# A change to a kernel

A Trainium2 kernel in raw Bass. Each change is traced through the code before it is run; then its result is given, and at the end why.

## The inputs

From the reference program:

~~~python
kernel_name = 'mk_conv_seq_d2_conv_nchw256_r4_1c3e29'
~~~

The reference program's inputs, by name, type and shape:

~~~text
x: float32 [32, 64, 16, 16]
L0_conv_gamma: float32 [64]
L0_conv_beta: float32 [64]
L1_conv_tm1_w: float32 [4, 64, 3, 3]
L1_conv_tm1_b: float32 [4]
L1_conv_tr1_w: float32 [2, 64, 3, 3]
L1_conv_tr1_b: float32 [2]
L1_conv_dcn1_w: float32 [64, 64, 3, 3]
L1_conv_bn1_g: float32 [64]
L1_conv_bn1_b: float32 [64]
L1_conv_tm2_w: float32 [4, 64, 3, 3]
L1_conv_tm2_b: float32 [4]
L1_conv_tr2_w: float32 [2, 64, 3, 3]
L1_conv_tr2_b: float32 [2]
L1_conv_dcn2_w: float32 [64, 64, 3, 3]
L1_conv_bn2_g: float32 [64]
L1_conv_bn2_b: float32 [64]
~~~

## The kernel

This version passes the check below. Parts that the changes do not touch are left out, as marked.

~~~python
from contextlib import ExitStack
from itertools import accumulate
import concourse.bass as bass
from concourse import mybir
F32 = mybir.dt.float32
F16 = mybir.dt.float16
U32 = mybir.dt.uint32
ALU = mybir.AluOpType
ACT = mybir.ActivationFunctionType
P = 128
B, C, H, W = 32, 64, 16, 16
HW = H * W
PAIRS = B // 2
TAPS = 9
HALVES = HW // P
ROWS_PER_CHUNK = P // W
PH, PW = H + 2, W + 2
OFFS = 6
TILE_COLS = 32
TAP_ROWS = 2 * OFFS
ROW_STEP = 10
TAP_ROW = [4 + k for k in range(TAPS)]
CENTRE = TAPS // 2
WC_COLS = (TAPS - 1) * TAP_ROWS + TILE_COLS
SP_TAPS = (4, 1, 7, 3)
POOL_TAPS = (0, 2, 5, 6, 8)
EPS = 1e-5
X_CHUNKS = 4
CHUNK_PAIRS = PAIRS // X_CHUNKS
GROUP = 2
JOIN_PAIRS = (1, 2, 2, 2, 2, 2, 2, 2, 1)
JOINS = [slice(sum(JOIN_PAIRS[:j]), sum(JOIN_PAIRS[:j + 1])) for j in range(len(JOIN_PAIRS))]
BLOCK_TAPS = 3
BLOCKS = TAPS // BLOCK_TAPS
ACT_TAPS = 2
ROW_CODES, COL_CODES, COARSE, REST = slice(0, 8), slice(8, 24), slice(24, 28), slice(28, 32)
FEATS = 32
BLOCK_ROWS = BLOCK_TAPS * FEATS
BLOCK_COLS = BLOCK_TAPS * C
SLOTS = 4
SLICES = HW // C
SLICE_BLOCKS = BLOCKS * SLICES
SPOTS = SLICE_BLOCKS * BLOCK_TAPS
PLACES = 4 * SPOTS
SLICE_PLACES = PLACES // SLICES
PLACE_SCALE = 32.0
ROUND_TO_EVEN_PLACE = PLACE_SCALE * 1.5 * 2.0 ** 24
ROUND_TO_QUARTER = 1.5 * 2.0 ** 21
WEIGHT_UNIT = 2.0 / PLACE_SCALE ** 2
FEAT_OPS = 15
FEAT_OP_NEEDS = {2: 1, 3: 2, 4: 2, 5: 2, 6: 3, 7: 6, 8: 5, 9: 7, 10: 5, 11: 9, 12: 8, 13: 8, 14: 11, 15: 14}
FIRST_OPS, NEXT_OPS = range(1, 8), range(8, FEAT_OPS + 1)
PIXEL_ROWS = (slice(0, 3), slice(P - 3, P))
BN_OPS = 7
CONST_SIZES = dict(ident=P, fold=P, combine=2 * SLICE_PLACES, combine_taps=SLICE_PLACES, combine_pixels=SLICE_PLACES, iota=C, edges=2)
CONST_ENDS = list(accumulate(CONST_SIZES.values()))
CONSTS = {name: (end - size, end) for (name, size), end in zip(CONST_SIZES.items(), CONST_ENDS)}
CONST_COLS = CONST_ENDS[-1]
CODES = 16
CONST16_COLS = 3 * P + CODES
def wait(eng, sem, value):
    if isinstance(value, int) and value <= 0:
        return
    eng.wait_ge(sem, value)
def for_pairs(eng, first, body):
    body(first, 0, 0)
    body(first + 1, 1, 1)
    with eng.Fori(1, PAIRS // 2 - 2) as i:
        body(2 * i + first, 0, None)
        body(2 * i + first + 1, 1, None)
    for t in range(PAIRS - 4, PAIRS):
        body(first + t, t % 2, t)
def program(nc, x, consts, consts16, conv_w, conv_b, dcn_w, vecs, out):
    x_dram = x.rearrange("(t i) c h w -> (i c) t (h w)", i=2)
    out_dram = out.rearrange("(t i) c h w -> (i c) t (h w)", i=2)
    with ExitStack() as ctx:
        def sb(name, shape, dt=F32):
            return ctx.enter_context(nc.sbuf_tensor(name, shape, dt))
        def ps(name, shape, dt=F32):
            return ctx.enter_context(nc.psum_tensor(name, shape, dt))
        def sem(name):
            return ctx.enter_context(nc.semaphore(name))
        xs = sb("xs", [P, PAIRS, HW])
        raw = sb("raw", [P, PAIRS, HW])
        cst = sb("cst", [P, CONST_COLS])
# ... lines 86 to 106 left out
        S = sb("S", [P, 2, HALVES, BLOCK_TAPS, 2 * HW])
        Z = sb("Z", [P, 2, 2, HALVES, BLOCK_COLS])
        lower_sums = sb("lower_sums", [P, HW])
        sums = sb("sums", [P, 2, PAIRS])
        rinv = sb("rinv", [P, PAIRS])
        squares = sb("squares", [P, PAIRS, 2])
        gram_sb = sb("gram_sb", [P, C])
        neg_cos = sb("neg_cos", [P, C])
        top8 = sb("top8", [P, 8])
        top8_at = sb("top8_at", [P, 8], U32)
        partner = sb("partner", [P, 1])
        pick = sb("pick", [P, P])
        pick_t = sb("pick_t", [P, P])
        gmean = sb("gmean", [P, 2, PAIRS])
        gvar = sb("gvar", [P, PAIRS])
# ... lines 122 to 125 left out
        bmv = sb("bmv", [P, 2])
# ... lines 127 to 134 left out
        build_ps = ps("build_ps", [P, BLOCK_TAPS, 512])
        z_ps = ps("z_ps", [P, 2, 512])
        acc_ps = ps("acc_ps", [P, 2, 512])
        side_ps = ps("side_ps", [P, 2, HW])
        ident = cst[:, CONSTS["ident"][0]:CONSTS["ident"][1]]
        fold = cst[:, CONSTS["fold"][0]:CONSTS["fold"][1]]
        combine = cst[:, CONSTS["combine"][0]:CONSTS["combine"][1]]
        combine_taps = cst[:, CONSTS["combine_taps"][0]:CONSTS["combine_taps"][1]]
        combine_pixels = cst[:, CONSTS["combine_pixels"][0]:CONSTS["combine_pixels"][1]]
        edges = cst[:, CONSTS["edges"][0]:CONSTS["edges"][1]]
# ... lines 145 to 147 left out
        iota = cst[:, CONSTS["iota"][0]:CONSTS["iota"][1]]
        taken = feats[:, :, 0:BLOCK_TAPS, :]
        place_ps = side_ps[:, 1, 0:PLACES].rearrange("p (n s k) -> p n s k", s=SLICES, k=4 * BLOCK_TAPS)
        halves = (slice(0, C), slice(C, P))
        xn = raw
        xn_t = S[:, 0, 0, :, :]
        x_in = [sem(f"x_in{i}") for i in range(X_CHUNKS)]
        ident_in = sem("ident_in")
        consts_in = sem("consts_in")
# ... lines 157 to 159 left out
        cleared = sem("cleared")
        stat_step = sem("stat_step")
        sums_ready = sem("sums_ready")
        rinv_step = sem("rinv_step")
        norms = sem("norms")
        setup_dve = sem("setup_dve")
        xn_by_act = sem("xn_by_act")
        xn_by_dve = sem("xn_by_dve")
        xn_turned = sem("xn_turned")
        xn_t_ready = sem("xn_t_ready")
        gram_step = sem("gram_step")
        gstd_ready = sem("gstd_ready")
        norm0_ready = sem("norm0_ready")
# ... lines 173 to 207 left out
        bn_folded = sem("bn_folded")
# ... lines 209 to 215 left out
        def by_taps(T, layer):
            return T - 1 - 2 * layer
        def turned(T):
            return 16 * (T + 1)
        turned_ps = (acc_ps[:, 0, 0:2 * P], acc_ps[:, 1, 0:2 * P])
        def move_taps(eng, taps, shifted):
            for k in taps:
                by = (k // 3 - 1) * W + k % 3 - 1
                rows = slice(TAP_ROW[k], TAP_ROW[k] + (TAP_ROWS - 1) * ROW_STEP + 1, ROW_STEP)
                eng.dma_start(moved[rows, max(0, -by):HW - max(0, by)],
                              conv_sb[rows, max(0, by):HW + min(0, by)]).then_inc(shifted, 16)
        @block.sync
        def _(sp):
            for g in range(X_CHUNKS):
                chunk = slice(g * CHUNK_PAIRS, (g + 1) * CHUNK_PAIRS)
                sp.dma_start(xs[:, chunk, :], x_dram[:, chunk, :]).then_inc(x_in[g], 16)
                if g == 0:
                    sp.dma_start(ident, consts[:, 0:CONSTS["fold"][0]]).then_inc(ident_in, 16)
            sp.wait_ge(x_in[X_CHUNKS - 2], 16)
            sp.dma_start(cst[:, CONSTS["fold"][0]:CONST_COLS], consts[:, CONSTS["fold"][0]:CONST_COLS]).then_inc(consts_in, 16)
            sp.dma_start(cst16[:, :], consts16).then_inc(consts16_in, 16)
            def shift(T, layer, after_places=False):
                sp.wait_ge(masked, by_taps(T, layer))
                sp.sem_inc(turn_gate, 1)
                if after_places:
                    sp.wait_ge(places_done, T)
                move_taps(sp, SP_TAPS, shifted_by_sp)
            def turn_feats(T, parity, first_slice=0):
                sp.wait_ge(feat_step, FEAT_OPS * (T + 1))
                sp.sem_inc(turn_gate, 1)
                wait(sp, built, BLOCKS * (T - 1))
                sp.sem_inc(turn_gate, 1)
                sp.dma_start_transpose(feat_rows[:, parity, first_slice:, :],
                                       feats[:, first_slice:, :, :].rearrange("p n j f -> p (n j f)")).then_inc(feats_turned, 16)
            sp.wait_ge(cleared, 8)
            for rows in PIXEL_ROWS:
                sp.dma_start(moved[rows, :], consts[rows, CONST_COLS:CONST_COLS + HW]).then_inc(pixels_in, 16)
            for layer in range(2):
                first = PAIRS * layer
                turn_feats(first, 0, SLICES)
                shift(first + 2, layer)
                turn_feats(first + 1, 1)
                def body(T, parity, index):
                    if index is None or index < PAIRS - 3:
                        shift(T + 3, layer, index == 0)
                    if index is None or index < PAIRS - 2:
                        turn_feats(T + 2, parity)
                for t in range(PAIRS):
                    body(first + t, t % 2, t)
            for j, pairs in enumerate(JOINS):
                sp.wait_ge(rectified, j + 1)
                sp.dma_start(out_dram[:, pairs, :], raw[:, pairs, :]).then_inc(stored, 16)
            sp.wait_ge(stored, 16 * len(JOINS))
        @block.gpsimd
        def _(pool):
            pool.memset(bc[:, :], 0.0).then_inc(cleared, 1)
            pool.memset(bc_centre[:, :], 0.0).then_inc(cleared, 1)
            pool.memset(pick[:, :], 0.0).then_inc(cleared, 1)
            pool.memset(xpad[0][:, :, :], 0.0).then_inc(cleared, 1)
            pool.memset(xpad[1][:, :, :], 0.0).then_inc(cleared, 1)
            pool.memset(minus2[:, :], -2.0).then_inc(cleared, 1)
            pool.memset(moved[:, :], 0.0).then_inc(cleared, 1)
            pool.memset(feats[:, :, :, :].rearrange("p n j f -> p (n j f)"), 0.0).then_inc(cleared, 1)
            pool.wait_ge(cleared, 2)
            pool.dma_start(wc[:, :, :], conv_w).then_inc(weights_in, 16)
            for i in range(2):
                rows = slice(i * C, (i + 1) * C)
                pool.dma_start(vec[rows, :], vecs).then_inc(weights_in, 16)
                at = TAP_ROW[CENTRE] + i * OFFS * ROW_STEP
                pool.dma_start(bc_centre[at:at + (OFFS - 1) * ROW_STEP + 1:ROW_STEP, :], conv_b).then_inc(weights_in, 16)
                pool.dma_start(bc[i * OFFS:(i + 1) * OFFS, :], conv_b).then_inc(weights_in, 16)
            pool.wait_ge(x_in[X_CHUNKS - 2], 16)
            for i in range(2):
                rows = slice(i * C, (i + 1) * C)
                pool.dma_start(wz[rows, :, 0, :], dcn_w).then_inc(weights_in, 16)
            pool.wait_ge(consts_in, 16)
            pool.wait_ge(weights_in, 16 * 9)
            by_block = wz[:, :, :, :].rearrange("p l h (b t) -> p l h b t", b=BLOCKS)
            act_cols, dve_cols = slice(0, ACT_TAPS * C), slice(ACT_TAPS * C, BLOCK_COLS)
            for layer in range(2):
                pool.tensor_copy(by_block[:, layer, 1, :, act_cols], by_block[:, layer, 0, :, act_cols]).then_inc(wz_ready, 1)
                pool.tensor_scalar(by_block[:, layer, 1, :, dve_cols], by_block[:, layer, 0, :, dve_cols], -1.0, None,
                                   ALU.mult).then_inc(wz_ready, 1)
            def shift(T, layer, after_places=False):
                pool.wait_ge(conv_copied, T + 1)
                pool.sem_inc(mask_gate, 1)
                columns = conv_sb[:, :].rearrange("p (h w) -> p h w", w=W)[:, :, 0:W:W - 1]
                pool.tensor_tensor(columns, columns, edges.unsqueeze(1).broadcast_to([P, H, 2]), ALU.mult).then_inc(masked, 1)
                pool.wait_ge(masked, by_taps(T, layer))
                pool.sem_inc(mask_gate, 1)
                if after_places:
                    pool.wait_ge(places_done, T)
                move_taps(pool, POOL_TAPS, shifted_by_pool)
            def flatten(T, parity):
                wait(pool, padded, T + 1)
                pool.wait_ge(padded_by_dve, T // PAIRS + 1)
                wait(pool, z_done, BLOCKS * (T - 1))
                pool.sem_inc(pool_gate, 1)
                pool.tensor_copy(xflat[parity][:, :].rearrange("p (h w) -> p h w", w=W),
                                 xpad[parity][:, 1:H + 1, 1:W + 1]).then_inc(flattened, 1)
            for layer in range(2):
                first = PAIRS * layer
                if layer == 1:
                    pool.wait_ge(padded, PAIRS)
                    for t in range(PAIRS):
                        pool.tensor_scalar(xs[:, t, :], xs[:, t, :], scale0[:, t:t + 1], shift0[:, t:t + 1],
                                           ALU.mult, ALU.add).then_inc(residual, 1)
                flatten(first, 0)
                flatten(first + 1, 1)
                shift(first + 2, layer)
                def body(T, parity, index):
                    if index == 0:
                        flatten(T + 2, parity)
                    if index < PAIRS - 3:
                        shift(T + 3, layer, index == 0)
                    if 0 < index < PAIRS - 2:
                        flatten(T + 2, parity)
                for t in range(PAIRS):
                    body(first + t, t % 2, t)
        @block.scalar
        def _(act):
            def copy_turned(j):
                act.wait_ge(xn_turned, j + 1)
                if j >= 2:
                    act.wait_ge(gram_step, j - 1)
                act.activation(xn_t[:, j % 2, :], build_ps[:, j % 2, :], ACT.Copy).then_inc(xn_t_ready, 1)
            def norm(g):
                chunk = slice(g * CHUNK_PAIRS, (g + 1) * CHUNK_PAIRS)
                act.wait_ge(stat_step, 4 * (g + 1))
                act.activation(rinv[:, chunk], sums[:, 1, chunk], ACT.Sqrt).then_inc(norms, 1)
            norm(0)
            for g in range(X_CHUNKS - 1):
                act.wait_ge(rinv_step, 2 * (g + 1))
                for t in (g * CHUNK_PAIRS + 2, g * CHUNK_PAIRS + 3):
                    act.activation(xn[:, t, :], xs[:, t, :], ACT.Copy, scale=rinv[:, t:t + 1]).then_inc(xn_by_act, 1)
                norm(g + 1)
                copy_turned(2 * g)
                copy_turned(2 * g + 1)
            copy_turned(PAIRS // 2 - 2)
            copy_turned(PAIRS // 2 - 1)
            act.wait_ge(setup_dve, 12)
            act.activation(gstd[:, :], gvar[:, :], ACT.Sqrt).then_inc(gstd_ready, 1)
            def pad(T, parity, t, layer, lines=H):
                wait(act, conv_done, T - 1)
                wait(act, flattened, T - 1)
                inner = xpad[parity][:, 1:lines + 1, 1:W + 1]
                if layer == 0:
                    act.activation(inner, xs[:, t, 0:lines * W].rearrange("p (h w) -> p h w", w=W), ACT.Identity,
                                   bias=shift0[:, bass.ds(t, 1)], scale=scale0[:, bass.ds(t, 1)]).then_inc(padded, 1)
                else:
                    act.activation(inner, raw[:, t, 0:lines * W].rearrange("p (h w) -> p h w", w=W), ACT.Relu,
                                   bias=bshift[:, 0:1], scale=bscale[:, 0:1]).then_inc(padded, 1)
            def copy_conv(T, layer, bank):
                wait(act, conv_done, T + 1)
                wait(act, places_done, T)
                if bank == 1:
                    for n, copied in ((0, conv_half), (1, conv_copied)):
                        act.activation(conv_sb[:, n * P:(n + 1) * P], acc_ps[:, 1, n * P:(n + 1) * P], ACT.Identity,
                                       bias=bc[:, layer:layer + 1]).then_inc(copied, 1)
                    return
                act.activation(conv_sb[:, :], acc_ps[:, 0, 0:HW], ACT.Identity, bias=bc[:, layer:layer + 1]).then_inc(conv_copied, 1)
            def copy_taps(T, layer, after_shift=False):
                wait(act, conv_done, T + 1)
                if after_shift:
                    wait(act, shifted_by_sp, 16 * len(SP_TAPS) * by_taps(T - 1, layer))
                    wait(act, shifted_by_pool, 16 * len(POOL_TAPS) * by_taps(T - 1, layer))
                else:
                    wait(act, places_done, T)
                act.activation(conv_sb[:, :], side_ps[:, 0, :], ACT.Identity,
                               bias=bc_centre[:, layer:layer + 1]).then_inc(conv_copied, 1)
            def copy_Z(T, parity, b):
                wait(act, z_done, BLOCKS * T + b + 1)
                act.activation(Z[:, (parity + b) % 2, :, :, :].rearrange("p i h c -> p i (h c)"),
                               z_ps[:, :, 0:HALVES * BLOCK_COLS], ACT.Copy).then_inc(z_copied, 1)
            def rectify(T, parity, b, halves_now=(0, 1)):
                wait(act, built, BLOCKS * T + b + 1)
                for half in halves_now:
                    act.activation(S[:, (parity + b) % 2, half, 0:ACT_TAPS, :], build_ps[:, 0:ACT_TAPS, :], ACT.Relu,
                                   bias=minus2[:, :], scale=1.0 if half == 0 else -1.0).then_inc(S_by_act, 1)
            def keep_sums(T):
                wait(act, sampled, BLOCKS * (T + 1))
                wait(act, raw_ready, T)
                act.activation(lower_sums[:, :], acc_ps[:, 1, 0:HW], ACT.Copy).then_inc(lower_kept, 1)
            def keep_crossed(T):
                wait(act, sampled, BLOCKS * T + 1)
                wait(act, raw_ready, T)
                act.activation(lower_sums[:, 0:P], acc_ps[:, 1, 0:P], ACT.Copy).then_inc(lower_kept, 1)
                act.activation(lower_sums[:, P:HW], acc_ps[:, 0, P:HW], ACT.Copy).then_inc(crossed_kept, 1)
            def rectify_first_half(T):
                wait(act, built, BLOCKS * T + 1)
                for j, ready in ((0, first_tap), (1, S_by_act)):
                    act.activation(S[:, 0, 0, j, :], build_ps[:, j, :], ACT.Relu, bias=minus2[:, :]).then_inc(ready, 1)
# ... lines 408 to 460 left out
            for j, pairs in enumerate(JOINS):
                act.wait_ge(joined, j + 1)
                act.activation(raw[:, pairs, :], raw[:, pairs, :], ACT.Relu, bias=bshift[:, 1:2]).then_inc(rectified, 1)
        @block.tensor
        def _(pe):
            pe.wait_ge(ident_in, 16)
            def keep_busy(count):
                for n in range(count):
                    pe.matmul(build_ps[:, BLOCK_TAPS - 1, 0:P], ident, ident, start=True, stop=True, skip_group_check=True)
            keep_busy(10)
            def turn(j):
                if j == PAIRS // 2 - 1:
                    pe.wait_ge(xn_by_dve, 2 * (X_CHUNKS + 1))
                else:
                    pe.wait_ge(xn_by_act if j % 2 else xn_by_dve, 2 * (j // 2 + 1))
                if j >= 2:
                    pe.wait_ge(xn_t_ready, j - 1)
                for i in range(2):
                    for h in range(HALVES):
                        q = 2 * i + h
                        mm = pe.transpose(build_ps[:, j % 2, q * P:(q + 1) * P],
                                          xn[:, 2 * j + i, h * P:(h + 1) * P], ident)
                mm.then_inc(xn_turned, 1)
            def gram(j):
                pe.wait_ge(xn_t_ready, j + 1)
                for q in range(4):
                    for i in range(2):
                        at = q * P + i * C
                        slab = xn_t[:, j % 2, at:at + C]
                        mm = pe.matmul(acc_ps[i * C:(i + 1) * C, 0, 0:C], slab, slab, start=(j == 0 and q == 0),
                                       stop=(j == PAIRS // 2 - 1 and q == 3))
                mm.then_inc(gram_step, 1)
            turn(0)
            for j in range(1, PAIRS // 2):
                turn(j)
                gram(j - 1)
            gram(PAIRS // 2 - 1)
            pe.wait_ge(setup_dve, 1)
            pe.wait_ge(consts_in, 16)
            pe.matmul(side_ps[:, 0, 0:C], fold, gram_sb[:, :], start=True, stop=True).then_inc(gram_step, 1)
            keep_busy(6)
            pe.wait_ge(setup_dve, 8)
            pe.transpose(side_ps[:, 1, 0:P], pick[:, :], ident).then_inc(gram_step, 1)
            pe.wait_ge(setup_dve, 9)
            pe.wait_ge(sums_ready, X_CHUNKS)
            pe.matmul(side_ps[:, 0, 0:2 * PAIRS], pick_t[:, :], sums[:, :, :].rearrange("p a t -> p (a t)"),
                      start=True, stop=True).then_inc(gram_step, 1)
            keep_busy(7)
            pe.wait_ge(weights_in, 16 * 9)
            pe.wait_ge(wz_ready, 4)
            pe.wait_ge(consts16_in, 16)
            def conv(T, parity, layer, out):
                wait(pe, padded, T + 1)
                for k in range(TAPS):
                    dy, dx = k // 3, k % 3
                    for g in range(4) if k == TAPS - 1 else (k % 4,):
                        rows = (slice(g * H // 4, (g + 1) * H // 4) if k == TAPS - 1 else slice(0, H))
                        mm = pe.matmul(out[32 * g:32 * g + 32, rows.start * W:rows.stop * W], wc[:, layer, k * TAP_ROWS:k * TAP_ROWS + TILE_COLS],
                                       xpad[parity][:, rows.start + dy:rows.stop + dy, dx:dx + W],
                                       start=(k < 4), stop=(k == TAPS - 1), skip_group_check=True)
                mm.then_inc(conv_done, 1)
            def conv_taps(T, parity, layer, places_read):
                wait(pe, padded, T + 1)
                wait(pe, feat_step, FEAT_OPS * places_read + 1)
                pe.sem_inc(pe_gate, 1)
                for i in range(2):
                    mm = pe.matmul(side_ps[halves[i], 0, :], wc[halves[i], layer, WC_COLS:WC_COLS + C],
                                   xpad[parity][halves[i], 1:H + 1, 1:W + 1], start=True, stop=True)
                mm.then_inc(conv_done, 1)
            def places_of_taps(T, layer):
                wait(pe, shifted_by_sp, 16 * len(SP_TAPS) * by_taps(T, layer))
                wait(pe, shifted_by_pool, 16 * len(POOL_TAPS) * by_taps(T, layer))
                pe.sem_inc(pe_gate, 1)
                for n in range(SLICES):
                    for i in range(2):
                        mm = pe.matmul(place_ps[halves[i], :, n, :], moved[halves[i], n * C:(n + 1) * C],
                                       combine_taps[halves[i], :], start=True, stop=True)
                mm.then_inc(places_done, 1)
            def turn_first(T):
                wait(pe, feat_step, FEAT_OPS * (T + 1))
                wait(pe, raw_ready, T)
                for n in range(SLICES):
                    mm = pe.matmul(turned_ps[n // 2][:, n % 2 * P:(n % 2 + 1) * P],
                                   feats[:, n, :, :].rearrange("p j f -> p (j f)"), ident16, start=True, stop=True)
                mm.then_inc(first_turned, 1)
            def places_of_pixels(T):
                wait(pe, feat_step, FEAT_OPS * (T - 1) + 1)
                pe.sem_inc(pe_gate, 1)
                for n in range(SLICES):
                    for i in range(2):
                        pe.matmul(place_ps[halves[i], :, n, :], moved[halves[i], n * C:(n + 1) * C],
                                  combine_pixels[halves[i], :], start=(n == 0), stop=False, skip_group_check=True)
# ... lines 553 to 642 left out
            for layer in range(2):
# ... lines 644 to 703 left out
                if layer == 0:
                    keep_busy(4)
                pe.wait_ge(bn_dve, BN_OPS * layer + 1)
                pe.matmul(side_ps[:, 1, 0:2], fold, bmv[:, :], start=True, stop=True).then_inc(bn_folded, 1)
                if layer == 0:
                    keep_busy(6)
        @block.vector
        def _(dve):
            def normalise(g, part):
                chunk = slice(g * CHUNK_PAIRS, (g + 1) * CHUNK_PAIRS)
                if part == 0:
                    dve.wait_ge(norms, g + 1)
                    dve.tensor_scalar(rinv[:, chunk], rinv[:, chunk], 1e-12, None, ALU.max).then_inc(rinv_step, 1)
                elif part == 1:
                    dve.wait_ge(rinv_step, 2 * g + 1)
                    dve.reciprocal(rinv[:, chunk], rinv[:, chunk]).then_inc(rinv_step, 1)
                else:
                    dve.wait_ge(rinv_step, 2 * g + 2)
                    for t in ((chunk.start + part - 2,) if g < X_CHUNKS - 1 else
                              (chunk.start + 2 * part - 4, chunk.start + 2 * part - 3)):
                        dve.tensor_scalar(xn[:, t, :], xs[:, t, :], rinv[:, t:t + 1], None, ALU.mult).then_inc(xn_by_dve, 1)
            for g in range(X_CHUNKS):
                chunk = slice(g * CHUNK_PAIRS, (g + 1) * CHUNK_PAIRS)
                dve.wait_ge(x_in[g], 16)
                for n in range(CHUNK_PAIRS):
                    ins = dve.bn_stats(bstats[:, chunk.start + n, :], xs[:, chunk.start + n, :])
                    if n == CHUNK_PAIRS - 1:
                        ins.then_inc(stat_step, 1)
                    if g >= 1:
                        normalise(g - 1, n)
                parts = bstats[:, chunk, :].rearrange("p t (e s) -> p t e s", e=2)
                dve.wait_ge(stat_step, 4 * g + 1)
                dve.tensor_tensor(squares[:, chunk, :], parts[:, :, :, 1], parts[:, :, :, 1], ALU.mult).then_inc(stat_step, 1)
                dve.wait_ge(stat_step, 4 * g + 2)
                dve.scalar_tensor_tensor(out=squares[:, chunk, :], in0=squares[:, chunk, :], scalar=HW / 2.0,
                                         in1=parts[:, :, :, 2], op0=ALU.mult, op1=ALU.add).then_inc(stat_step, 1)
                dve.wait_ge(stat_step, 4 * g + 3)
                dve.tensor_tensor(sums[:, 1, chunk], squares[:, chunk, 0], squares[:, chunk, 1], ALU.add).then_inc(stat_step, 1)
                dve.tensor_tensor(sums[:, 0, chunk], parts[:, :, 0, 1], parts[:, :, 1, 1], ALU.add).then_inc(sums_ready, 1)
            for part in range(4):
                normalise(X_CHUNKS - 1, part)
            dve.wait_ge(gram_step, PAIRS // 2)
            dve.tensor_scalar(gram_sb[:, :], acc_ps[:, 0, 0:C], 1.0 / B, None, ALU.mult).then_inc(setup_dve, 1)
            dve.wait_ge(consts_in, 16)
            dve.wait_ge(gram_step, PAIRS // 2 + 1)
            dve.tensor_copy(neg_cos[:, :], side_ps[:, 0, 0:C]).then_inc(setup_dve, 1)
            dve.wait_ge(setup_dve, 2)
            dve.scalar_tensor_tensor(out=neg_cos[:, :], in0=neg_cos[:, :], scalar=-1.0, in1=neg_cos[:, :],
                                     op0=ALU.mult, op1=ALU.min).then_inc(setup_dve, 1)
            dve.wait_ge(setup_dve, 3)
            dve.max(top8[:, :], neg_cos[:, :]).then_inc(setup_dve, 1)
            dve.wait_ge(setup_dve, 4)
            dve.max_index(top8_at[:, :], top8[:, :], neg_cos[:, :]).then_inc(setup_dve, 1)
            dve.wait_ge(setup_dve, 5)
            dve.tensor_copy(partner[:, :], top8_at[:, GROUP - 1:GROUP]).then_inc(setup_dve, 1)
            dve.wait_ge(setup_dve, 6)
            dve.wait_ge(cleared, 8)
            for i in range(2):
                rows = slice(i * C, (i + 1) * C)
                dve.tensor_scalar(pick[rows, rows], iota[rows, :], partner[rows, :], None, ALU.is_equal).then_inc(setup_dve, 1)
            dve.wait_ge(ident_in, 16)
            dve.wait_ge(gram_step, PAIRS // 2 + 2)
            dve.tensor_tensor(pick_t[:, :], side_ps[:, 1, 0:P], ident, ALU.add).then_inc(setup_dve, 1)
            dve.wait_ge(gram_step, PAIRS // 2 + 3)
            dve.tensor_scalar(gmean[:, 0, :], side_ps[:, 0, 0:PAIRS], -HW / 2.0 / (GROUP * HW), None, ALU.mult)
            dve.tensor_scalar(gmean[:, 1, :], side_ps[:, 0, PAIRS:2 * PAIRS], 1.0 / (GROUP * HW), None,
                              ALU.mult).then_inc(setup_dve, 1)
            dve.wait_ge(setup_dve, 10)
            dve.tensor_tensor(gvar[:, :], gmean[:, 0, :], gmean[:, 0, :], ALU.mult).then_inc(setup_dve, 1)
            dve.wait_ge(setup_dve, 11)
            dve.scalar_tensor_tensor(out=gvar[:, :], in0=gmean[:, 1, :], scalar=EPS, in1=gvar[:, :],
                                     op0=ALU.add, op1=ALU.subtract).then_inc(setup_dve, 1)
            dve.wait_ge(gstd_ready, 1)
            dve.reciprocal(gstd[:, :], gstd[:, :]).then_inc(setup_dve, 1)
            dve.wait_ge(setup_dve, 13)
            dve.wait_ge(weights_in, 16 * 9)
            dve.tensor_scalar(scale0[:, :], gstd[:, :], vec[:, 0:1], None, ALU.mult).then_inc(setup_dve, 1)
            dve.tensor_tensor(shift0[:, :], gmean[:, 0, :], gstd[:, :], ALU.mult).then_inc(setup_dve, 1)
            dve.wait_ge(setup_dve, 15)
            dve.tensor_scalar(shift0[:, :], shift0[:, :], vec[:, 0:1], vec[:, 1:2], ALU.mult, ALU.add).then_inc(norm0_ready, 1)
            def features(T, ops, layer, conv_ahead=False):
                done = FEAT_OPS * T
# ... lines 786 to 844 left out
            def rectify(T, parity, b):
                wait(dve, built, BLOCKS * T + b + 1)
                slot = (parity + b) % 2
                dve.tensor_scalar(S[:, slot, 0, ACT_TAPS, :], build_ps[:, ACT_TAPS, :], -2.0, 0.0,
                                  ALU.add, ALU.max).then_inc(S_by_dve, 1)
                dve.tensor_scalar(S[:, slot, 1, ACT_TAPS, :], build_ps[:, ACT_TAPS, :], 2.0, 0.0,
                                  ALU.add, ALU.min).then_inc(S_by_dve, 1)
            def keep_sums(T, t):
                wait(dve, sampled, BLOCKS * (T + 1))
                dve.tensor_copy(raw[:, t, :], acc_ps[:, 0, 0:HW]).then_inc(upper_kept, 1)
                wait(dve, upper_kept, T + 1)
                wait(dve, lower_kept, T + 1)
                dve.tensor_tensor(raw[:, t, :], raw[:, t, :], lower_sums[:, :], ALU.add).then_inc(raw_ready, 1)
# ... lines 858 to 869 left out
            def statistics(T, t):
                wait(dve, raw_ready, T + 1)
                dve.bn_stats(bstats[:, t, :], raw[:, t, :]).then_inc(stats_ready, 1)
            dve.wait_ge(consts16_in, 16)
            dve.wait_ge(cleared, 8)
            for layer in range(2):
# ... lines 876 to 921 left out
                dve.wait_ge(stats_ready, (PAIRS + 1) * (layer + 1))
                dve.bn_aggr(bmv[:, :], bstats[:, :, :].rearrange("p t s -> p (t s)")).then_inc(bn_dve, 1)
                dve.wait_ge(bn_folded, layer + 1)
                dve.scalar_tensor_tensor(out=mean_off[:, :], in0=side_ps[:, 1, 0:1], scalar=-0.5, in1=bmv[:, 0:1],
                                         op0=ALU.mult, op1=ALU.add).then_inc(bn_dve, 1)
                dve.tensor_scalar(half_var[:, :], side_ps[:, 1, 1:2], 0.5, EPS, ALU.mult, ALU.add).then_inc(bn_dve, 1)
                dve.tensor_scalar(minus_mean[:, :], side_ps[:, 1, 0:1], -0.5, None, ALU.mult).then_inc(bn_dve, 1)
                dve.wait_ge(bn_dve, done + 3)
                dve.scalar_tensor_tensor(out=batch_var[:, :], in0=mean_off[:, :], scalar=mean_off[:, :],
                                         in1=half_var[:, :], op0=ALU.mult, op1=ALU.add).then_inc(bn_dve, 1)
                dve.wait_ge(bn_std, layer + 1)
                dve.reciprocal(rstd[:, :], batch_std[:, :]).then_inc(bn_dve, 1)
                dve.wait_ge(bn_dve, done + 6)
                dve.tensor_scalar(bscale[:, layer:layer + 1], rstd[:, :], vec[:, 2 * layer + 2:2 * layer + 3], None,
                                  ALU.mult).then_inc(bn_dve, 1)
                dve.wait_ge(bn_dve, done + 7)
                dve.scalar_tensor_tensor(out=bshift[:, layer:layer + 1], in0=bscale[:, layer:layer + 1],
                                         scalar=minus_mean[:, :], in1=vec[:, 2 * layer + 3:2 * layer + 4],
                                         op0=ALU.mult, op1=ALU.add).then_inc(bn_ready, 1)
            dve.wait_ge(bn_ready, 2)
            for pairs in JOINS:
                dve.wait_ge(residual, pairs.stop)
                dve.scalar_tensor_tensor(out=raw[:, pairs, :], in0=raw[:, pairs, :], scalar=bscale[:, 1:2],
                                         in1=xs[:, pairs, :], op0=ALU.mult, op1=ALU.add).then_inc(joined, 1)
def shape_constants():
    import numpy as np
    part = np.arange(P)
    c = np.zeros((P, CONST_COLS + HW), np.float32)
    def put(name, a):
        c[:, CONSTS[name][0]:CONSTS[name][1]] = a
    put("ident", np.eye(P))
    put("fold", part[:, None] % C == part[None, :] % C)
    taps = np.arange(TAPS).reshape(BLOCKS, BLOCK_TAPS, 1)
    sums = np.zeros((OFFS, BLOCKS, BLOCK_TAPS, 2, 2), np.float32)
    for axis in range(2):
# ... lines 957 to 960 left out
    combine = np.zeros((P, 2, SLICE_PLACES), np.float32)
# ... lines 962 to 976 left out
    for rows in PIXEL_ROWS:
# ... lines 978 to 982 left out
    edges = np.ones((P, 2), np.float32)
# ... lines 984 to 1003 left out
        at = j % 2 * P
        c16[j * FEATS:(j + 1) * FEATS, at:at + P] = m
    return c, c16
def kernel(**inputs):
# ... lines 1008 to 1011 left out
    consts, consts16 = shape_constants()
# ... lines 1013 to 1027 left out
    for name, v in (("x", a["x"]), ("consts", consts), ("consts16", consts16), ("conv_w", conv_w), ("conv_b", conv_b),
# ... lines 1029 to 1031 left out
        args.append(nc.dram_tensor(f"in_{name}", v.shape, mybir.dt.from_np(v.dtype), kind="ExternalInput").ap())
    args.append(nc.dram_tensor("out_0", (B, C, H, W), F32, kind="ExternalOutput").ap())
# ... lines 1034 to 1036 left out
~~~

## The check

Each version is built for the chip and then run in the instruction-level simulator with its race detector on. The run must end, and the outputs must be finite and agree with the reference within bounds. A version can fail by a data race, a semaphore race, a deadlock, NaN or inf, wrong values, a read of memory that it has not written, or a refusal by the build. The simulator fills memory that was never written with NaN and refuses most reads of bytes that still belong to an earlier tile.

## Change 1, to the kernel above

~~~diff
--- before.py
+++ after.py
@@ -52,7 +52,7 @@
 FIRST_OPS, NEXT_OPS = range(1, 8), range(8, FEAT_OPS + 1)
 PIXEL_ROWS = (slice(0, 3), slice(P - 3, P))
 BN_OPS = 7
-CONST_SIZES = dict(ident=P, fold=P, combine=2 * SLICE_PLACES, combine_taps=SLICE_PLACES, combine_pixels=SLICE_PLACES, iota=C, edges=2)
+CONST_SIZES = dict(ident=P, combine=2 * SLICE_PLACES, combine_taps=SLICE_PLACES, combine_pixels=SLICE_PLACES, iota=C, edges=2)
 CONST_ENDS = list(accumulate(CONST_SIZES.values()))
 CONSTS = {name: (end - size, end) for (name, size), end in zip(CONST_SIZES.items(), CONST_ENDS)}
 CONST_COLS = CONST_ENDS[-1]
@@ -110,7 +110,8 @@
         sums = sb("sums", [P, 2, PAIRS])
         rinv = sb("rinv", [P, PAIRS])
         squares = sb("squares", [P, PAIRS, 2])
-        gram_sb = sb("gram_sb", [P, C])
+        fold = sb("fold", [P, P])
+        ident_by_count = sb("ident_by_count", [P, C])
         neg_cos = sb("neg_cos", [P, C])
         top8 = sb("top8", [P, 8])
         top8_at = sb("top8_at", [P, 8], U32)
@@ -137,7 +138,6 @@
         acc_ps = ps("acc_ps", [P, 2, 512])
         side_ps = ps("side_ps", [P, 2, HW])
         ident = cst[:, CONSTS["ident"][0]:CONSTS["ident"][1]]
-        fold = cst[:, CONSTS["fold"][0]:CONSTS["fold"][1]]
         combine = cst[:, CONSTS["combine"][0]:CONSTS["combine"][1]]
         combine_taps = cst[:, CONSTS["combine_taps"][0]:CONSTS["combine_taps"][1]]
         combine_pixels = cst[:, CONSTS["combine_pixels"][0]:CONSTS["combine_pixels"][1]]
@@ -149,8 +149,9 @@
         taken = feats[:, :, 0:BLOCK_TAPS, :]
         place_ps = side_ps[:, 1, 0:PLACES].rearrange("p (n s k) -> p n s k", s=SLICES, k=4 * BLOCK_TAPS)
         halves = (slice(0, C), slice(C, P))
-        xn = raw
-        xn_t = S[:, 0, 0, :, :]
+        x_t = [S[:, 0, j // 2, j % 2, :] for j in range(4)]
+        dots = raw[:, :, 0:C]
+        kept_gram = raw[:, :, C:2 * C]
         x_in = [sem(f"x_in{i}") for i in range(X_CHUNKS)]
         ident_in = sem("ident_in")
         consts_in = sem("consts_in")
@@ -163,10 +164,13 @@
         rinv_step = sem("rinv_step")
         norms = sem("norms")
         setup_dve = sem("setup_dve")
-        xn_by_act = sem("xn_by_act")
-        xn_by_dve = sem("xn_by_dve")
-        xn_turned = sem("xn_turned")
-        xn_t_ready = sem("xn_t_ready")
+        folds_made = sem("folds_made")
+        x_turned = sem("x_turned")
+        x_t_ready = sem("x_t_ready")
+        gram_done = sem("gram_done")
+        gram_kept = sem("gram_kept")
+        rinv_rows = sem("rinv_rows")
+        scaled_dots = sem("scaled_dots")
         gram_step = sem("gram_step")
         gstd_ready = sem("gstd_ready")
         norm0_ready = sem("norm0_ready")
@@ -218,6 +222,7 @@
         def turned(T):
             return 16 * (T + 1)
         turned_ps = (acc_ps[:, 0, 0:2 * P], acc_ps[:, 1, 0:2 * P])
+        turn_banks = ((build_ps[:, 0, :], build_ps[:, 1, :]), (build_ps[:, 2, :], z_ps[:, 0, :]))
         def move_taps(eng, taps, shifted):
             for k in taps:
                 by = (k // 3 - 1) * W + k % 3 - 1
@@ -230,9 +235,9 @@
                 chunk = slice(g * CHUNK_PAIRS, (g + 1) * CHUNK_PAIRS)
                 sp.dma_start(xs[:, chunk, :], x_dram[:, chunk, :]).then_inc(x_in[g], 16)
                 if g == 0:
-                    sp.dma_start(ident, consts[:, 0:CONSTS["fold"][0]]).then_inc(ident_in, 16)
+                    sp.dma_start(ident, consts[:, 0:CONSTS["combine"][0]]).then_inc(ident_in, 16)
             sp.wait_ge(x_in[X_CHUNKS - 2], 16)
-            sp.dma_start(cst[:, CONSTS["fold"][0]:CONST_COLS], consts[:, CONSTS["fold"][0]:CONST_COLS]).then_inc(consts_in, 16)
+            sp.dma_start(cst[:, CONSTS["combine"][0]:CONST_COLS], consts[:, CONSTS["combine"][0]:CONST_COLS]).then_inc(consts_in, 16)
             sp.dma_start(cst16[:, :], consts16).then_inc(consts16_in, 16)
             def shift(T, layer, after_places=False):
                 sp.wait_ge(masked, by_taps(T, layer))
@@ -284,6 +289,15 @@
                 at = TAP_ROW[CENTRE] + i * OFFS * ROW_STEP
                 pool.dma_start(bc_centre[at:at + (OFFS - 1) * ROW_STEP + 1:ROW_STEP, :], conv_b).then_inc(weights_in, 16)
                 pool.dma_start(bc[i * OFFS:(i + 1) * OFFS, :], conv_b).then_inc(weights_in, 16)
+            pool.wait_ge(ident_in, 16)
+            pool.wait_ge(cleared, 8)
+            for rows in halves:
+                pool.tensor_scalar(ident_by_count[rows, :], ident[rows, rows], 1.0 / B, None, ALU.mult).then_inc(folds_made, 1)
+            pool.wait_ge(folds_made, 2)
+            for rows in halves:
+                pool.tensor_copy(fold[rows, :].rearrange("p (c n) -> p c n", c=2),
+                                 ident[rows, rows].unsqueeze(1).broadcast_to([C, 2, C])).then_inc(folds_made, 1)
+            pool.wait_ge(folds_made, 4)
             pool.wait_ge(x_in[X_CHUNKS - 2], 16)
             for i in range(2):
                 rows = slice(i * C, (i + 1) * C)
@@ -335,25 +349,24 @@
         @block.scalar
         def _(act):
             def copy_turned(j):
-                act.wait_ge(xn_turned, j + 1)
-                if j >= 2:
-                    act.wait_ge(gram_step, j - 1)
-                act.activation(xn_t[:, j % 2, :], build_ps[:, j % 2, :], ACT.Copy).then_inc(xn_t_ready, 1)
+                act.wait_ge(x_turned, j + 1)
+                if j >= 4:
+                    act.wait_ge(gram_done, j // 2 - 1)
+                act.activation(x_t[j % 4], turn_banks[j // 2 % 2][j % 2], ACT.Copy).then_inc(x_t_ready, 1)
+            def keep_gram(g):
+                act.wait_ge(gram_done, g + 1)
+                act.activation(kept_gram[:, g * CHUNK_PAIRS:(g + 1) * CHUNK_PAIRS, :],
+                               acc_ps[:, g % 2, 0:CHUNK_PAIRS * C].rearrange("p (t c) -> p t c", c=C), ACT.Copy).then_inc(gram_kept, 1)
             def norm(g):
                 chunk = slice(g * CHUNK_PAIRS, (g + 1) * CHUNK_PAIRS)
                 act.wait_ge(stat_step, 4 * (g + 1))
                 act.activation(rinv[:, chunk], sums[:, 1, chunk], ACT.Sqrt).then_inc(norms, 1)
-            norm(0)
-            for g in range(X_CHUNKS - 1):
-                act.wait_ge(rinv_step, 2 * (g + 1))
-                for t in (g * CHUNK_PAIRS + 2, g * CHUNK_PAIRS + 3):
-                    act.activation(xn[:, t, :], xs[:, t, :], ACT.Copy, scale=rinv[:, t:t + 1]).then_inc(xn_by_act, 1)
-                norm(g + 1)
+            for g in range(X_CHUNKS):
                 copy_turned(2 * g)
                 copy_turned(2 * g + 1)
-            copy_turned(PAIRS // 2 - 2)
-            copy_turned(PAIRS // 2 - 1)
-            act.wait_ge(setup_dve, 12)
+                norm(g)
+                keep_gram(g)
+            act.wait_ge(setup_dve, 11)
             act.activation(gstd[:, :], gvar[:, :], ACT.Sqrt).then_inc(gstd_ready, 1)
             def pad(T, parity, t, layer, lines=H):
                 wait(act, conv_done, T - 1)
@@ -464,44 +477,65 @@
         @block.tensor
         def _(pe):
             pe.wait_ge(ident_in, 16)
-            def keep_busy(count):
+            def keep_busy(count, into=build_ps[:, BLOCK_TAPS - 1, 0:P]):
                 for n in range(count):
-                    pe.matmul(build_ps[:, BLOCK_TAPS - 1, 0:P], ident, ident, start=True, stop=True, skip_group_check=True)
-            keep_busy(10)
-            def turn(j):
-                if j == PAIRS // 2 - 1:
-                    pe.wait_ge(xn_by_dve, 2 * (X_CHUNKS + 1))
+                    pe.matmul(into, ident, ident, start=True, stop=True, skip_group_check=True)
+            def turn(g):
+                pe.wait_ge(x_in[g], 16)
+                if g >= 2:
+                    pe.wait_ge(x_t_ready, 2 * (g - 1))
+                for j in range(2):
+                    for i in range(2):
+                        for h in range(HALVES):
+                            q = 2 * i + h
+                            mm = pe.transpose(turn_banks[g % 2][j][:, q * P:(q + 1) * P],
+                                              xs[:, CHUNK_PAIRS * g + 2 * j + i, h * P:(h + 1) * P], ident)
+                    mm.then_inc(x_turned, 1)
+            def gram(g):
+                if g >= 2:
+                    pe.wait_ge(gram_kept, g - 1)
+                for n in range(CHUNK_PAIRS):
+                    if n % 2 == 0:
+                        pe.wait_ge(x_t_ready, 2 * g + n // 2 + 1)
+                    for h in range(HALVES):
+                        for i in range(2):
+                            at = (n % 2 * HALVES + h) * P + i * C
+                            slab = x_t[(2 * g + n // 2) % 4][:, at:at + C]
+                            mm = pe.matmul(acc_ps[halves[i], g % 2, n * C:(n + 1) * C], slab, slab,
+                                           start=(h == 0), stop=(h == HALVES - 1))
+                mm.then_inc(gram_done, 1)
+            def spread_rinv(g):
+                pe.wait_ge(rinv_step, 2 * (g + 1))
+                if g == 0:
+                    pe.wait_ge(folds_made, 4)
                 else:
-                    pe.wait_ge(xn_by_act if j % 2 else xn_by_dve, 2 * (j // 2 + 1))
-                if j >= 2:
-                    pe.wait_ge(xn_t_ready, j - 1)
-                for i in range(2):
-                    for h in range(HALVES):
-                        q = 2 * i + h
-                        mm = pe.transpose(build_ps[:, j % 2, q * P:(q + 1) * P],
-                                          xn[:, 2 * j + i, h * P:(h + 1) * P], ident)
-                mm.then_inc(xn_turned, 1)
-            def gram(j):
-                pe.wait_ge(xn_t_ready, j + 1)
-                for q in range(4):
+                    pe.wait_ge(scaled_dots, CHUNK_PAIRS * g)
+                for n in range(CHUNK_PAIRS):
+                    t = CHUNK_PAIRS * g + n
                     for i in range(2):
-                        at = q * P + i * C
-                        slab = xn_t[:, j % 2, at:at + C]
-                        mm = pe.matmul(acc_ps[i * C:(i + 1) * C, 0, 0:C], slab, slab, start=(j == 0 and q == 0),
-                                       stop=(j == PAIRS // 2 - 1 and q == 3))
-                mm.then_inc(gram_step, 1)
+                        mm = pe.matmul(z_ps[halves[i], 1, n * C:(n + 1) * C], rinv[halves[i], t:t + 1].broadcast_to([C, C]),
+                                       ident_by_count[halves[i], :], start=True, stop=True)
+                mm.then_inc(rinv_rows, 1)
+            def fold_dots(g):
+                for n in range(CHUNK_PAIRS):
+                    t = CHUNK_PAIRS * g + n
+                    pe.wait_ge(scaled_dots, t + 1)
+                    mm = pe.matmul(side_ps[:, 0, 0:C], fold[:, :], dots[:, t, :], start=(t == 0), stop=(t == PAIRS - 1))
+                return mm
             turn(0)
-            for j in range(1, PAIRS // 2):
-                turn(j)
-                gram(j - 1)
-            gram(PAIRS // 2 - 1)
-            pe.wait_ge(setup_dve, 1)
-            pe.wait_ge(consts_in, 16)
-            pe.matmul(side_ps[:, 0, 0:C], fold, gram_sb[:, :], start=True, stop=True).then_inc(gram_step, 1)
+            gram(0)
+            keep_busy(2, side_ps[:, 1, 0:P])
+            for g in range(1, X_CHUNKS):
+                turn(g)
+                spread_rinv(g - 1)
+                gram(g)
+                fold_dots(g - 1)
+            spread_rinv(X_CHUNKS - 1)
+            fold_dots(X_CHUNKS - 1).then_inc(gram_step, 1)
             keep_busy(6)
+            pe.wait_ge(setup_dve, 7)
+            pe.transpose(side_ps[:, 1, 0:P], pick[:, :], ident).then_inc(gram_step, 1)
             pe.wait_ge(setup_dve, 8)
-            pe.transpose(side_ps[:, 1, 0:P], pick[:, :], ident).then_inc(gram_step, 1)
-            pe.wait_ge(setup_dve, 9)
             pe.wait_ge(sums_ready, X_CHUNKS)
             pe.matmul(side_ps[:, 0, 0:2 * PAIRS], pick_t[:, :], sums[:, :, :].rearrange("p a t -> p (a t)"),
                       start=True, stop=True).then_inc(gram_step, 1)
@@ -704,7 +738,7 @@
                 if layer == 0:
                     keep_busy(4)
                 pe.wait_ge(bn_dve, BN_OPS * layer + 1)
-                pe.matmul(side_ps[:, 1, 0:2], fold, bmv[:, :], start=True, stop=True).then_inc(bn_folded, 1)
+                pe.matmul(side_ps[:, 1, 0:2], fold[:, :], bmv[:, :], start=True, stop=True).then_inc(bn_folded, 1)
                 if layer == 0:
                     keep_busy(6)
         @block.vector
@@ -714,14 +748,17 @@
                 if part == 0:
                     dve.wait_ge(norms, g + 1)
                     dve.tensor_scalar(rinv[:, chunk], rinv[:, chunk], 1e-12, None, ALU.max).then_inc(rinv_step, 1)
-                elif part == 1:
+                else:
                     dve.wait_ge(rinv_step, 2 * g + 1)
                     dve.reciprocal(rinv[:, chunk], rinv[:, chunk]).then_inc(rinv_step, 1)
-                else:
-                    dve.wait_ge(rinv_step, 2 * g + 2)
-                    for t in ((chunk.start + part - 2,) if g < X_CHUNKS - 1 else
-                              (chunk.start + 2 * part - 4, chunk.start + 2 * part - 3)):
-                        dve.tensor_scalar(xn[:, t, :], xs[:, t, :], rinv[:, t:t + 1], None, ALU.mult).then_inc(xn_by_dve, 1)
+            def scale_dots(g, n):
+                t = CHUNK_PAIRS * g + n
+                if n == 0:
+                    dve.wait_ge(rinv_step, 2 * (g + 1))
+                    dve.wait_ge(gram_kept, g + 1)
+                    dve.wait_ge(rinv_rows, g + 1)
+                dve.scalar_tensor_tensor(out=dots[:, t, :], in0=kept_gram[:, t, :], scalar=rinv[:, t:t + 1],
+                                         in1=z_ps[:, 1, n * C:(n + 1) * C], op0=ALU.mult, op1=ALU.mult).then_inc(scaled_dots, 1)
             for g in range(X_CHUNKS):
                 chunk = slice(g * CHUNK_PAIRS, (g + 1) * CHUNK_PAIRS)
                 dve.wait_ge(x_in[g], 16)
@@ -729,57 +766,64 @@
                     ins = dve.bn_stats(bstats[:, chunk.start + n, :], xs[:, chunk.start + n, :])
                     if n == CHUNK_PAIRS - 1:
                         ins.then_inc(stat_step, 1)
-                    if g >= 1:
+                    if g >= 1 and n < 2:
                         normalise(g - 1, n)
                 parts = bstats[:, chunk, :].rearrange("p t (e s) -> p t e s", e=2)
                 dve.wait_ge(stat_step, 4 * g + 1)
                 dve.tensor_tensor(squares[:, chunk, :], parts[:, :, :, 1], parts[:, :, :, 1], ALU.mult).then_inc(stat_step, 1)
+                if g >= 1:
+                    scale_dots(g - 1, 0)
                 dve.wait_ge(stat_step, 4 * g + 2)
                 dve.scalar_tensor_tensor(out=squares[:, chunk, :], in0=squares[:, chunk, :], scalar=HW / 2.0,
                                          in1=parts[:, :, :, 2], op0=ALU.mult, op1=ALU.add).then_inc(stat_step, 1)
+                if g >= 1:
+                    scale_dots(g - 1, 1)
                 dve.wait_ge(stat_step, 4 * g + 3)
                 dve.tensor_tensor(sums[:, 1, chunk], squares[:, chunk, 0], squares[:, chunk, 1], ALU.add).then_inc(stat_step, 1)
+                if g >= 1:
+                    scale_dots(g - 1, 2)
+                    scale_dots(g - 1, 3)
                 dve.tensor_tensor(sums[:, 0, chunk], parts[:, :, 0, 1], parts[:, :, 1, 1], ALU.add).then_inc(sums_ready, 1)
-            for part in range(4):
+            for part in range(2):
                 normalise(X_CHUNKS - 1, part)
-            dve.wait_ge(gram_step, PAIRS // 2)
-            dve.tensor_scalar(gram_sb[:, :], acc_ps[:, 0, 0:C], 1.0 / B, None, ALU.mult).then_inc(setup_dve, 1)
+            for n in range(CHUNK_PAIRS):
+                scale_dots(X_CHUNKS - 1, n)
             dve.wait_ge(consts_in, 16)
-            dve.wait_ge(gram_step, PAIRS // 2 + 1)
+            dve.wait_ge(gram_step, 1)
             dve.tensor_copy(neg_cos[:, :], side_ps[:, 0, 0:C]).then_inc(setup_dve, 1)
-            dve.wait_ge(setup_dve, 2)
+            dve.wait_ge(setup_dve, 1)
             dve.scalar_tensor_tensor(out=neg_cos[:, :], in0=neg_cos[:, :], scalar=-1.0, in1=neg_cos[:, :],
                                      op0=ALU.mult, op1=ALU.min).then_inc(setup_dve, 1)
+            dve.wait_ge(setup_dve, 2)
+            dve.max(top8[:, :], neg_cos[:, :]).then_inc(setup_dve, 1)
             dve.wait_ge(setup_dve, 3)
-            dve.max(top8[:, :], neg_cos[:, :]).then_inc(setup_dve, 1)
+            dve.max_index(top8_at[:, :], top8[:, :], neg_cos[:, :]).then_inc(setup_dve, 1)
             dve.wait_ge(setup_dve, 4)
-            dve.max_index(top8_at[:, :], top8[:, :], neg_cos[:, :]).then_inc(setup_dve, 1)
+            dve.tensor_copy(partner[:, :], top8_at[:, GROUP - 1:GROUP]).then_inc(setup_dve, 1)
             dve.wait_ge(setup_dve, 5)
-            dve.tensor_copy(partner[:, :], top8_at[:, GROUP - 1:GROUP]).then_inc(setup_dve, 1)
-            dve.wait_ge(setup_dve, 6)
             dve.wait_ge(cleared, 8)
             for i in range(2):
                 rows = slice(i * C, (i + 1) * C)
                 dve.tensor_scalar(pick[rows, rows], iota[rows, :], partner[rows, :], None, ALU.is_equal).then_inc(setup_dve, 1)
             dve.wait_ge(ident_in, 16)
-            dve.wait_ge(gram_step, PAIRS // 2 + 2)
+            dve.wait_ge(gram_step, 2)
             dve.tensor_tensor(pick_t[:, :], side_ps[:, 1, 0:P], ident, ALU.add).then_inc(setup_dve, 1)
-            dve.wait_ge(gram_step, PAIRS // 2 + 3)
+            dve.wait_ge(gram_step, 3)
             dve.tensor_scalar(gmean[:, 0, :], side_ps[:, 0, 0:PAIRS], -HW / 2.0 / (GROUP * HW), None, ALU.mult)
             dve.tensor_scalar(gmean[:, 1, :], side_ps[:, 0, PAIRS:2 * PAIRS], 1.0 / (GROUP * HW), None,
                               ALU.mult).then_inc(setup_dve, 1)
+            dve.wait_ge(setup_dve, 9)
+            dve.tensor_tensor(gvar[:, :], gmean[:, 0, :], gmean[:, 0, :], ALU.mult).then_inc(setup_dve, 1)
             dve.wait_ge(setup_dve, 10)
-            dve.tensor_tensor(gvar[:, :], gmean[:, 0, :], gmean[:, 0, :], ALU.mult).then_inc(setup_dve, 1)
-            dve.wait_ge(setup_dve, 11)
             dve.scalar_tensor_tensor(out=gvar[:, :], in0=gmean[:, 1, :], scalar=EPS, in1=gvar[:, :],
                                      op0=ALU.add, op1=ALU.subtract).then_inc(setup_dve, 1)
             dve.wait_ge(gstd_ready, 1)
             dve.reciprocal(gstd[:, :], gstd[:, :]).then_inc(setup_dve, 1)
-            dve.wait_ge(setup_dve, 13)
+            dve.wait_ge(setup_dve, 12)
             dve.wait_ge(weights_in, 16 * 9)
             dve.tensor_scalar(scale0[:, :], gstd[:, :], vec[:, 0:1], None, ALU.mult).then_inc(setup_dve, 1)
             dve.tensor_tensor(shift0[:, :], gmean[:, 0, :], gstd[:, :], ALU.mult).then_inc(setup_dve, 1)
-            dve.wait_ge(setup_dve, 15)
+            dve.wait_ge(setup_dve, 14)
             dve.tensor_scalar(shift0[:, :], shift0[:, :], vec[:, 0:1], vec[:, 1:2], ALU.mult, ALU.add).then_inc(norm0_ready, 1)
             def features(T, ops, layer, conv_ahead=False):
                 done = FEAT_OPS * T
@@ -950,7 +994,6 @@
     def put(name, a):
         c[:, CONSTS[name][0]:CONSTS[name][1]] = a
     put("ident", np.eye(P))
-    put("fold", part[:, None] % C == part[None, :] % C)
     taps = np.arange(TAPS).reshape(BLOCKS, BLOCK_TAPS, 1)
     sums = np.zeros((OFFS, BLOCKS, BLOCK_TAPS, 2, 2), np.float32)
     for axis in range(2):
~~~

### Trace

1. Hunks in order.
   - Constants: `fold` leaves `CONST_SIZES` and `cst` shrinks by 128 columns.
   - SBUF: `gram_sb` is replaced by `fold` [128,128] and `ident_by_count` [128,64].
   - Aliases: `x_t` (four slabs in `S[:,0]`), `dots` and `kept_gram` in `raw`.
   - Semaphores: four go and seven come.
   - `turn_banks` uses build_ps 0, 1, 2 and z_ps 0.
   - SP: DMA bounds move to `combine`.
   - Pool: builds the two new tensors.
   - ACT: `copy_turned`, `keep_gram`, `norm`.
   - PE: `turn`, `gram`, `spread_rinv`, `fold_dots`, renumbered waits. The PE wait on `consts_in` goes.
   - DVE: `scale_dots`, and `setup_dve` and `gram_step` are renumbered.
   - Host: `put("fold")` goes.

2. Space and bounds. cst loses 512 B, `gram_sb` 256 B; the new tensors take 512 + 256 B, so net growth is 0. The first DMA covers columns 0:128, equal to `ident`; the second covers 128:CONST_COLS on both sides. `moved` reads from the new `CONST_COLS`, where the host array of `CONST_COLS + HW` columns follows. The body of `shape_constants` is partly left out.

3. Pool builds. `ident[rows, rows]` for 0:64 and 64:128 is an identity of 64 in each half. `fold[rows]` becomes two copies side by side, so fold[p,q] = (p%64 == q%64), the old constant. `ident_in` is waited. `folds_made` reaches 2, then 4. All operands are SBUF, and the only tensor input is `ident`, which a DMA writes, so no Q7 core reads another core's output. First PE reads: `spread_rinv(0)` waits `folds_made` 4, which also covers `fold` in `fold_dots` and in the later bn matmul.

4. Do the turns land right? `turn(g)`: block q = 2i+h of bank j holds pair 4g+2j+i. `gram` takes pair n from slab (2g+n//2)%4 at (n%2*2+h)*128 + 64i. For n=3, g=1: slab 3, q = 2+h, which is j=1, i=1. `copy_turned(3)` fills x_t[3] from turn_banks[1][1] = z_ps 0. They match.

5. Reuse of turn banks. turn(2) rewrites build_ps 0 and 1 and waits `x_t_ready` 2, both copies of g=0. turn(3) waits 4. x_t reuse: copy 4 waits `gram_done` 1, copy 6 waits 2; gram(0) and gram(1) are done. Closed.

6. acc_ps. gram(0) uses bank 0, gram(1) bank 1; gram(2) waits `gram_kept` 1, gram(3) waits 2. ACT reads the bank PE is not writing. Accumulation bits: per n, the h=0 matmul of half i clears only its two quadrants, h=1 adds; the two halves interleave but lie in different quadrants. The next n's start clears bits and not data, as the Trainium skill's PSUM page states, and the earlier n is already complete. Closed.

7. `spread_rinv`. lhsT [64,64] is rinv with step 0, rhs is I/32, so out[m,n] = rinv[n]/32 on every row of the half. K and M are 64, at partitions 0 or 64 on both sides. The two row tiles write different quadrants of z_ps 1; the measured collision between row tiles is within one bank and quadrant. z_ps 1 is reused only after `scaled_dots` 4g. turn(1) and turn(3) write z_ps 0, a different bank from the one DVE reads.

8. `scale_dots`. in0 is SBUF, in1 PSUM, scalar SBUF: one PSUM tensor input, and not two SBUF tensors. The value is gram[c,c'] * rinv[c] * rinv[c']/32, the old normalised gram over B. It waits `rinv_step` 2(g+1), `gram_kept` g+1 and `rinv_rows` g+1. Every DVE read after its own rinv write is behind `rinv_step`.

9. Does the open group in `fold_dots` survive? It starts at t=0 and stops at t=15 in side_ps. side_ps is one 2 KiB bank, so any other start there would clear its bits. `keep_busy(2, side_ps[:, 1, 0:P])` runs before fold_dots(0). Between t=0 and t=15 PE writes only build_ps, z_ps and acc_ps. The transpose of `pick` into side_ps comes after the group and after `setup_dve` 7, so also after DVE's read of `side_ps[:, 0, 0:C]`. Closed.

10. Can the loop deadlock? First trip: ACT copies 0 and 1 (PE turn(0)), norm(0) needs stat_step 4, given by DVE g=0 with no outside wait but x_in. keep_gram(0) needs gram(0), which needs those copies. DVE g=1: normalise(0) needs norms 1; scale_dots(0,0) needs gram_kept 1 and rinv_rows 1. PE turn(1) needs x_in[1], then spread_rinv(0) needs rinv_step 2 and folds_made 4. All arrive without scale_dots.

11. Middle, g=2: PE turn(2), spread_rinv(1) needs rinv_step 4 and scaled_dots 4 (from DVE g=1), gram(2) needs gram_kept 1 and copies 4 and 5. ACT reaches them after keep_gram(1), which needs gram(1), before fold_dots(0) in PE order. ACT norm(1) needs stat_step 8, which comes after scale_dots(0,1), already free. Last: spread_rinv(3) needs rinv_step 8 and scaled_dots 12, both before DVE's last scale_dots. keep_gram(3) needs gram(3), ahead of fold_dots(2). No cycle.

12. `setup_dve` count: copy 1, stt 2, max 3, max_index 4, partner 5, pick 6 and 7, pick_t 8, gmean 9, gvar 10 and 11, reciprocal 12, scale0 13, shift0 14. Waits: PE 7 and 8, ACT 11, DVE 1 to 5, 9, 10, 12, 14. All name their producer. `gram_step` 1, 2, 3 are fold, transpose and pick matmul. Both match.

13. PE's wait on `consts_in` is gone; who covers `combine`, `combine_taps` and `combine_pixels`? DVE waits `consts_in` before `setup_dve` 1 and PE waits 7; `pe.wait_ge(wz_ready, 4)` also follows a pool wait on it. Closed.

14. Later owners. keep_busy(6) writes build_ps 2, whose last ACT read is copy 6, waited by gram(3). acc_ps and z_ps go to conv after scaled_dots 16, which implies gram_kept 4. `raw` is written later by DVE after gram_step 1 (PE done reading dots), and by ACT after setup_dve 11. `S` by ACT after gram_done 4. Body lines left out may add users, but those queues carry the waits.

15. Values. Dot products accumulate in fp32 before scaling rather than after, a rounding-level change. The pick of the second largest -|cos| could flip only on a near tie, which is unlikely.

16. Forecast: no fault found. The riskiest access is the long accumulation in side_ps beside other PE starts, closed by keep_busy's placement before `fold_dots(0)`; next is z_ps 1 reuse, closed by `pe.wait_ge(scaled_dots, CHUNK_PAIRS * g)`. The version is expected to pass.

Verdict before the run: it passes the check (chance of passing: 88 in 100).

### Result

The version passed the check. It also gave the right result on a Trainium2 chip.

## Why change 1 passed

A near version failed with a data race:

~~~text
PsumBankConflict: PSUM bank conflict (core 0): DVE READ(side_ps) and the earlier PE WRITE(side_ps) both use PSUM bank 7, partitions 0-31, and nothing orders them: the earlier instruction is PE instruction #152 and engine DVE is only synchronized with PE instructions through #146.
Prior Instruction I-1675 :  PE Matmult out=[dt.float32@side_ps_set+256:[[512, 128], [1, 128]]] in=[dt.float32@cst_set:[[338, 128], [1, 128]], dt.float32@cst_set:[[338, 128], [1, 128]]] start_tensor_calc=True stop_tensor_calc=True tile_size=(128, 128) tile_position=(0, 0) 
[cut]
~~~

From that version to this one:

~~~diff
--- before.py
+++ after.py
@@ -478,7 +478,7 @@
         def _(pe):
             pe.wait_ge(ident_in, 16)
-            def keep_busy(count):
+            def keep_busy(count, into=build_ps[:, BLOCK_TAPS - 1, 0:P]):
                 for n in range(count):
-                    pe.matmul(side_ps[:, 1, 0:P], ident, ident, start=True, stop=True, skip_group_check=True)
+                    pe.matmul(into, ident, ident, start=True, stop=True, skip_group_check=True)
             def turn(g):
                 pe.wait_ge(x_in[g], 16)
@@ -525,5 +525,5 @@
             turn(0)
             gram(0)
-            keep_busy(2)
+            keep_busy(2, side_ps[:, 1, 0:P])
             for g in range(1, X_CHUNKS):
                 turn(g)
~~~

The easiest place to break was the filler matmuls beside DVE's reads of `side_ps`. `fold_dots(X_CHUNKS - 1).then_inc(gram_step, 1)` releases DVE's `dve.tensor_copy(neg_cos[:, :], side_ps[:, 0, 0:C])`, and `keep_busy(6)` follows on PE with no wait between. The default `into=build_ps[:, BLOCK_TAPS - 1, 0:P]` sends those six to another bank.

In the near version every `keep_busy` wrote `side_ps[:, 1, 0:P]`. `side_ps` is 2 x 256 fp32, 2 KiB, one bank, so disjoint columns do not help. The message names DVE's read, PE's write at `side_ps_set+256` with `cst_set` on both inputs, bank 7, and DVE synchronized through #146 while the write is #152. The gap of six fits `keep_busy(6)` after the last fold matmul; the DVE instruction is cut, so the `neg_cos` copy is the likely reader.

The deciding rule is in the Trainium skill's PSUM page and the message: two engines must be ordered by bank and quadrant, not by address.

`keep_busy(2, side_ps[:, 1, 0:P])` is safe: it precedes `fold_dots(0)`, and DVE's first read of `side_ps` waits `gram_step` 1, which comes later on PE. The chip run was right for this version; the near version on a chip is not run.

The trace in hindsight. The forecast was right. Step 9 decided most of it: `side_ps` is one bank, and its two early filler matmuls precede the open group. Step 14 places `keep_busy(6)` in `build_ps` 2 and checks ACT's copy 6, but does not pair the filler with DVE's `neg_cos` read of `side_ps`, which is the race the near version met; step 16 ranks the accumulation bits instead. The result settles step 15's doubt about a flipped pick for these inputs. Steps 2 and 14 touched left-out lines (`shape_constants`, the loop bodies).

To carry over. When warm-up matmuls are added or retargeted in PSUM, list every read or write by another engine that a preceding semaphore increment releases, and compare by bank, since fillers issued after that increment are unordered with that access unless PE has since waited for it or for something that follows it.
